# A change to a kernel

A Trainium2 kernel in raw Bass. Each change is traced through the code before it is run; then its result is given, and at the end why.

## The inputs

The reference program's inputs, by name, type and shape:

~~~text
x: float32 [64, 128, 256]
ctx_1024: float32 [64, 128, 256]
g_xattn: float32 [2]
g_ffn: float32 [2]
L0_ffn_w1: float32 [1024, 256]
L0_ffn_conv_w: float32 [1024, 1, 3]
L0_ffn_conv_b: float32 [1024]
L0_ffn_w2: float32 [256, 1024]
L1_xattn_Wq: float32 [256, 256]
L1_xattn_Wk: float32 [256, 256]
L1_xattn_Wv: float32 [256, 256]
L1_ffn_gate_weight: float32 [8, 256]
L1_ffn_e_score_correction_bias: float32 [8]
L1_ffn_gate_proj: float32 [8, 128, 256]
L1_ffn_up_proj: float32 [8, 128, 256]
L1_ffn_down_proj: float32 [8, 256, 128]
~~~

## The kernel

This version passes the check below. Parts that the changes do not touch are left out, as marked.

~~~python
from contextlib import ExitStack
import concourse.bass as bass
from concourse import mybir
F32 = mybir.dt.float32
F16 = mybir.dt.float16
ALU = mybir.AluOpType
ACT = mybir.ActivationFunctionType
AX = mybir.AxisListType
P = 128
TILES = 64
D = 256
DC = D // P
# ... lines 13 to 20 left out
HID = 1024
HC = HID // P
GT = 4
GROUPS = TILES // GT
GW = GT * P
# ... lines 26 to 28 left out
WS = 32.0
XS = 64.0
LN_EPS = 1e-5
MAGIC = 12582912.0
def reach(engine, semaphore, value):
    if isinstance(value, int) and value <= 0:
        return
    engine.wait_ge(semaphore, value)
# ... lines 37 to 46 left out
def inside(t, count):
    return not isinstance(t, int) or 0 <= t < count
# ... lines 49 to 92 left out
def deviation_stage(nc, m, sem, name, start_loads=None):
# ... lines 94 to 123 left out
def projection_weights(nc, io, m, w_hi, w_lo, psum, make_spread, sem):
    with ExitStack() as ctx:
        raw = ctx.enter_context(nc.sbuf_tensor("proj_raw", [P, 3, DC, D], F32))
        hi = ctx.enter_context(nc.sbuf_tensor("proj_hi", [P, 3, DC, D], F16))
        lo = ctx.enter_context(nc.sbuf_tensor("proj_lo", [P, 3, DC, D], F16))
        loaded, hi_ok, lo_ok, turned, copied = (sem(f"proj_{n}") for n in ("loaded", "hi_ok", "lo_ok", "turned", "copied"))
# ... lines 130 to 135 left out
        def _(dve):
# ... lines 137 to 139 left out
            for n in range(4):
                dve.wait_ge(turned, n + 1)
                dst = (w_hi, w_lo)[n // 2][:, n % 2, :]
# ... lines 143 to 152 left out
        def _(pe):
            for n in range(4):
                pe.wait_ge((hi_ok, lo_ok)[n // 2], 1)
                reach(pe, copied, n - 1)
                src = (hi, lo)[n // 2]
# ... lines 158 to 167 left out
def attention_stage(nc, io, m, layer, sem_scope):
    L = layer
    scale = WS if layer else 1.0
# ... lines 171 to 173 left out
    with ExitStack() as ctx:
        held = []
        ctx.callback(recycle, nc, held)
        def sem(name):
            held.append(nc.alloc_semaphore(f"a{layer}_{name}"))
            return held[-1]
        def sb(name, shape, dt):
            return ctx.enter_context(nc.sbuf_tensor(f"a{layer}_{name}", shape, dt))
        def bank(name, dt=F32):
            return ctx.enter_context(nc.psum_tensor(f"a{layer}_{name}", [P, 2048 // (4 if dt == F32 else 2)], dt))
        turn = [bank("turn0", F16), bank("turn1", F16)]
# ... lines 185 to 212 left out
        normed = sb("normed", [P, 2, D], F32)
# ... lines 214 to 222 left out
        if layer:
            split = sb("split", [P, 2, 4, D], F16)
# ... lines 225 to 230 left out
        values_ok, evicted, out_ok, rsum_ok, out_read, fin_ok = (sem(n) for n in (
# ... lines 232 to 251 left out
        with nc.Block() as block:
# ... lines 253 to 261 left out
            def _(pe):
# ... lines 263 to 266 left out
                def do_scores(t, u, g, after_turn):
# ... lines 268 to 273 left out
                    for k in range(HG):
                        h, half = head_of(g, k)
# ... lines 276 to 279 left out
                def do_scores_t(t, u, g):
# ... lines 281 to 283 left out
                    for k in range(HG):
                        h, half = head_of(g, k)
                        r = SLOT * half
                        dst = score_t[g % 2][:, k * P:(k + 1) * P]
# ... lines 288 to 376 left out
            def _(dve):
                def take_max(t, g):
                    reach(dve, scores_ok, t * NG + (g + 1))
                    nc.vector.tensor_reduce(maxes[:, g * HG:(g + 1) * HG],
                                            score[g % len(score)][:, :].rearrange("p (h k) -> p h k", h=HG),
                                            AX.X, ALU.max).then_inc(max_ok, 1)
                def step(i, u):
# ... lines 384 to 386 left out
                    if run_exps:
                        reach(dve, m_turn, i - (EL - 1))
                        nc.vector.tensor_copy(neg_max_t[:, uE % 2, :], score[-1][:, :].bitcast(F16)[:, 0:P]).then_inc(m_copied, 1)
                    if run_front:
# ... lines 391 to 396 left out
                        nc.vector.tensor_scalar(normed[:, u % 2, :], m.x[:, i, :], m.mean[:, bass.ds(i, 1)], m.rstd[:, bass.ds(i, 1)],
                                                ALU.subtract, ALU.mult).then_inc(nf_ok, 1)
# ... lines 399 to 401 left out
                    if layer and inside(i - 2, TILES):
                        reach(dve, kh_ok, i - 1)
                        nc.vector.scalar_tensor_tensor(out=k_stack[:, (u - 2) % 2, :, 1, :], in0=heads(kv_ps[:, 0:D]), scalar=0.0,
                                                       in1=k_stack[:, (u - 2) % 2, :, 0, :], op0=ALU.max, op1=ALU.subtract).then_inc(kl_ok, 1)
                        reach(dve, values_ok, i - 5)
                        nc.vector.tensor_scalar(v_pad[:, (u - 2) % VR, :, 0:DH], heads(kv_ps[:, D:2 * D]), 0.0, gate[:, 0:1],
                                                ALU.max, ALU.mult).then_inc(v_ok, 1)
                    if run_project:
                        reach(dve, qh_ok, i)
                        nc.vector.scalar_tensor_tensor(out=q_stack[:, (u - 1) % 2, :, 2, :], in0=heads(q_ps[:, 0:D]), scalar=0.0,
                                                       in1=q_stack[:, (u - 1) % 2, :, 0, :], op0=ALU.max, op1=ALU.subtract).then_inc(ql_ok, 1)
                    if run_scores:
                        take_max(i - SL, 1)
                    if run_fin:
# ... lines 416 to 418 left out
                        nc.vector.reciprocal(rsum[:, :], sums[:, :, DH]).then_inc(rsum_ok, 1)
                    if run_turn:
                        reach(dve, q_turn, i - (TL - 1))
                        nc.vector.tensor_copy(q_turned[:, uT % 4, :, :], turn[0][:, :].rearrange("p (n k) -> p n k", k=P)).then_inc(q_copied, 1)
                    if run_fin:
                        reach(dve, rsum_ok, t + 1)
                        reach(dve, fin_ok, t - 1)
                        nc.vector.tensor_tensor(mixed[:, uF % 2, :].rearrange("p (n r d) -> p r n d", r=2, d=DH),
                                                out[:, :].rearrange("p (r n d) -> p r n d", r=2, d=VW)[:, :, :, 0:DH],
                                                rsum[:, :].rearrange("p (r n) -> p r n", r=2)[:, :, :, None].broadcast_to([P, 2, PAIRS, DH]),
                                                ALU.mult).then_inc(out_read, 1)
                    if run_scores:
                        take_max(i - SL, 2)
                    if run_scores:
                        take_max(i - SL, 3)
                        reach(dve, max_ok, (i - SL) * NG + NG)
                        nc.vector.tensor_scalar(neg_max[:, uS % 2, :, 0:PAIRS].rearrange("p r (a k) -> p r a k", k=HG),
                                                maxes[:, :].rearrange("p (a r k) -> p r a k", r=2, k=HG), -1.0 / (scale * scale), None,
                                                ALU.mult).then_inc(neg_ok, 1)
                    if layer and run_front:
                        reach(dve, s_turn, i + 1)
                        nc.vector.tensor_copy(split_t[:, u % 2, :, :], turn[0][:, :].rearrange("p (n k) -> p n k", k=P)).then_inc(s_copied, 1)
                    if inside(i - last_lag, TILES):
                        t = i - last_lag
                        reach(dve, fin_ok, t + 1)
# ... lines 444 to 446 left out
            def _(act):
                nc.scalar.preload_act_table(ACT.Exp)
                def do_exp(t, u, g):
# ... lines 450 to 452 left out
                    nc.scalar.activation(exp32[:, u % 2, g, :], score_t[g % 2][:, :], ACT.Exp, scale=DH ** -0.5 / (scale * scale)).then_inc(exp_ok, 1)
                def step(i, u):
# ... lines 455 to 459 left out
                    if inside(i, TILES):
                        if layer:
                            reach(act, s_turn, i - 1)
                            nc.scalar.activation(split[:, u % 2, 1, :], m.ctx[:, i, :], ACT.Copy).then_inc(ch_ok, 1)
                        else:
                            reach(act, k_turn, i - 1)
                            nc.scalar.activation(k_stack[:, u % KR, :, 0:3:2, :], twice(m.ctx[:, i, :]), ACT.Copy).then_inc(kh_ok, 1)
                    if layer and inside(i - 1, TILES):
                        reach(act, q_proj, i)
                        reach(act, k_turn, i - 2)
                        nc.scalar.activation(q_stack[:, (u - 1) % 2, :, 0:2, :], twice(q_ps[:, 0:D]), ACT.Relu).then_inc(qh_ok, 1)
                    if run_exps:
                        do_exp(i - EL, uE, 0)
                    if inside(i, TILES):
                        reach(act, nf_ok, i + 1)
                        if layer:
                            nc.scalar.activation(split[:, u % 2, 0, :], normed[:, u % 2, :], ACT.Copy).then_inc(nh_ok, 1)
                        else:
                            reach(act, q_turn, i - 1)
                            nc.scalar.activation(q_stack[:, u % 2, :, 0:2, :], twice(normed[:, u % 2, :]), ACT.Copy).then_inc(qh_ok, 1)
                    if run_exps:
                        do_exp(i - EL, uE, 1)
                    if inside(i - TL, TILES):
                        reach(act, k_turn, i - (TL - 1))
                        nc.scalar.activation(k_turned[:, (u - TL) % 4, :, :], turn[1][:, :].rearrange("p (n k) -> p n k", k=P), ACT.Copy).then_inc(k_copied, 1)
                    if run_exps:
                        do_exp(i - EL, uE, 2)
                    if layer and inside(i - 1, TILES):
                        reach(act, kv_proj, i)
                        nc.scalar.activation(k_stack[:, (u - 1) % 2, :, 0:3:2, :], twice(kv_ps[:, 0:D]), ACT.Relu).then_inc(kh_ok, 1)
                    if run_exps:
                        do_exp(i - EL, uE, 3)
                    if inside(i - VL, TILES):
                        t = i - VL
                        reach(act, values_ok, t + 1)
                        reach(act, out_ok, t)
                        nc.scalar.activation(out_t_sb[:].rearrange("p n k -> p (n k)"), out_t[:, :], ACT.Copy).then_inc(evicted, 1)
                run_steps(act, step, UNROLL, head, TILES, last_lag)
            @block.gpsimd
            def _(pool):
                def step(i, u):
                    if inside(i, TILES):
                        if layer:
                            reach(pool, ch_ok, i + 1)
                            nc.gpsimd.tensor_tensor(split[:, u % 2, 3, :], m.ctx[:, i, :], split[:, u % 2, 1, :],
                                                    ALU.subtract).then_inc(cl_ok, 1)
                        else:
                            reach(pool, kh_ok, i + 1)
                            nc.gpsimd.tensor_tensor(k_stack[:, u % KR, :, 1, :], heads(m.ctx[:, i, :]), k_stack[:, u % KR, :, 0, :],
                                                    ALU.subtract).then_inc(kl_ok, 1)
                            nc.gpsimd.tensor_tensor(v_pad[:, u % VR, :, 0:DH], heads(m.ctx[:, i, :]),
                                                    gate[:, 0:1, None].broadcast_to([P, HEADS, DH]), ALU.mult).then_inc(v_ok, 1)
                            reach(pool, qh_ok, i + 1)
                            nc.gpsimd.tensor_tensor(q_stack[:, u % 2, :, 2, :], heads(normed[:, u % 2, :]), q_stack[:, u % 2, :, 0, :],
                                                    ALU.subtract).then_inc(ql_ok, 1)
                    if layer and inside(i, TILES):
                        reach(pool, nh_ok, i + 1)
                        nc.gpsimd.tensor_tensor(split[:, u % 2, 2, :], normed[:, u % 2, :], split[:, u % 2, 0, :],
                                                ALU.subtract).then_inc(nl_ok, 1)
                    if inside(i - FL, TILES):
                        t = i - FL
                        reach(pool, out_read, t + 1)
                        nc.gpsimd.tensor_tensor(m.x[:, t, :], m.x[:, t, :], mixed[:, (u - FL) % 2, :], ALU.add).then_inc(fin_ok, 1)
                run_steps(pool, step, UNROLL, head, TILES, last_lag)
def bitnet_stage(nc, io, m):
    lag, head = 3, 4
    with ExitStack() as ctx:
        def sem(name):
            return ctx.enter_context(nc.semaphore(f"b_{name}"))
        def sb(name, shape, dt=F32):
# ... lines 530 to 539 stand in the diff
        conv_b = sb("conv_b", [P, HC])
# ... lines 541 to 550 stand in the diff
                "w_in", "taps_in", "rows_ok", "total_ok", "chain", "turned", "copied", "w1_in"))
            def start_loads(sp):
                sp.dma_start(raw[0][:].rearrange("p (c d) -> p c d", c=HC), io["L0_ffn_w1"].rearrange("(c p) d -> p c d", p=P)).then_inc(w1_in, 16)
                sp.dma_start(raw[1][:].rearrange("p (c d) -> p c d", c=DC), io["L0_ffn_w2"].rearrange("(c p) d -> p c d", p=P)).then_inc(w_in, 16)
                with nc.allow_non_contiguous_dma(reason="small"):
                    sp.dma_start(taps[:], io["L0_ffn_conv_w"].rearrange("(c p) a k -> p c (a k)", p=P)).then_inc(taps_in, 16)
                    sp.dma_start(conv_b[:], io["L0_ffn_conv_b"].rearrange("(c p) -> p c", p=P)).then_inc(taps_in, 16)
            deviation_stage(nc, m, sem, "deviation", start_loads)
            block = prep.enter_context(nc.Block())
# ... lines 560 to 566 stand in the diff
                    for k in range(8):
# ... lines 568 to 574 stand in the diff
            def _(dve):
                step = [0]
                def then(instruction):
                    step[0] += 1
                    instruction.then_inc(chain, 1)
                    dve.wait_ge(chain, step[0])
                dve.wait_ge(w1_in, 16)
                nc.vector.tensor_reduce(rows[:, 0:1], raw[0][:], AX.X, ALU.add, apply_absolute_value=True).then_inc(rows_ok, 1)
# ... lines 583 to 589 stand in the diff
                    then(nc.vector.tensor_scalar(scaled[n][:], scaled[n][:], MAGIC, 1.0, ALU.subtract, ALU.min))
# ... lines 591 to 624 stand in the diff
                def first_product(t, u, c):
                    if c == 0:
                        reach(pe, t_copied, 2 * t + 2)
                    reach(pe, tap_r, t * HC + (c - 1))
                    for d in range(DC):
                        for part in range(2):
                            last = nc.tensor.matmul(hid[c % 2][:, :], w1t[:, d, c * P:(c + 1) * P],
                                                    x_turned[:, d, part, :, :].rearrange("p t k -> p (t k)"),
                                                    start=(d == 0 and part == 0), stop=(d == DC - 1 and part == 1))
                    last.then_inc(hid_ok, 1)
                def second_product(t, half):
# ... lines 636 to 675 stand in the diff
                def convolve(t, u, c):
                    reach(dve, tap_l, t * HC + (c + 1))
# ... lines 678 to 811 stand in the diff
            def _(pool):
                def step(j, u):
                    for c in range(HC):
                        if inside(j - 1, GROUPS):
                            n = (j - 1) * HC + c
                            reach(pool, tap_l, n + 1)
                            reach(pool, tap_r, n + 1)
# ... lines 819 to 829 stand in the diff
        for c in range(DC):
            sp.dma_start(m.router_raw[:, c, :], io["L1_ffn_gate_weight"][:, c * P:(c + 1) * P].rearrange("e p -> p e")).then_inc(m.expert_loaded[3], 16)
    sp.dma_start(m.router_bias[:], io["L1_ffn_e_score_correction_bias"].rearrange("(a n) -> a n", a=1).broadcast_to([P, EXPERTS])).then_inc(m.expert_loaded[3], 16)
    for n, name in enumerate(("L1_ffn_gate_proj", "L1_ffn_up_proj")):
        sp.dma_start(m.expert_raw[n], io[name].rearrange("e i d -> i e d")).then_inc(m.expert_loaded[n], 16)
    down = io["L1_ffn_down_proj"].rearrange("e (c p) i -> c p e i", p=P)
    for c in range(DC):
        sp.dma_start(m.expert_raw[2][:, :, c * P:(c + 1) * P], down[c]).then_inc(m.expert_loaded[2], 16)
    for n, count in enumerate((16, 16, 32, 48)):
        sp.wait_ge(m.expert_loaded[n], count)
def expert_stage(nc, io, m):
    lag, head = 2, 2
    with ExitStack() as ctx:
        def sem(name):
            return ctx.enter_context(nc.semaphore(f"e_{name}"))
        def sb(name, shape, dt=F32):
            return ctx.enter_context(nc.sbuf_tensor(f"e_{name}", shape, dt))
        def bank(name, dt=F32):
            return ctx.enter_context(nc.psum_tensor(f"e_{name}", [P, 2048 // (4 if dt == F32 else 2)], dt))
        turn = [bank("turn0", F16), bank("turn1", F16)]
        gate_ps, up_ps, weight_ps, route_ps = (bank(n) for n in ("gate_ps", "up_ps", "weight_ps", "route_ps"))
        out = [bank("out0"), bank("out1")]
        wt = {name: sb(f"{name}_t", [P, 2, DC, EXPERTS * P], F16) for name in ("gate", "up")}
        down_t = sb("down_t", [P, 2, EXPERTS, D], F16)
        router = sb("router", [P, 2, DC, EXPERTS], F16)
        bias = m.router_bias
        select = sb("select", [4 * EXPERTS, EXPERTS, P], F16)
        before4 = sb("before4", [P, EGROUPS, EGROUPS])
        before8 = sb("before8", [P, EXPERTS, EXPERTS])
        res_gate = sb("res_gate", [P, 1])
        with ExitStack() as prep:
            raw, raw_r, loaded = m.expert_raw, m.router_raw, m.expert_loaded
            hi = [prep.enter_context(nc.sbuf_tensor(f"e_hi{n}", [P, EXPERTS, D], F16)) for n in range(3)]
            lo = [prep.enter_context(nc.sbuf_tensor(f"e_lo{n}", [P, EXPERTS, D], F16)) for n in range(3)]
            turn_lo = [bank[:, :].bitcast(F16) for bank in out]
            hi_made, lo_made, hi_turned, lo_turned, hi_copied, lo_copied, const_ok, route_ok = (sem(n) for n in (
                "hi_made", "lo_made", "hi_turned", "lo_turned", "hi_copied", "lo_copied", "const_ok", "route_ok"))
            def turned_to(n, part, c):
                if n < 2:
                    return wt[("gate", "up")[n]][:, part, c, :], lambda ap: ap
                return down_t[:, part, :, c * P:(c + 1) * P], lambda ap: ap.rearrange("p (e k) -> p e k", k=P)
# ... lines 871 to 888 left out
            def _(act):
                for n in range(4):
                    if n < 3:
                        act.wait_ge(loaded[n], 16 if n < 2 else 32)
                        nc.scalar.activation(hi[n][:], raw[n], ACT.Copy, scale=WS).then_inc(hi_made, 1)
                    for c in range(DC if n else 0):
                        act.wait_ge(hi_turned, 2 * (n - 1) + c + 1)
                        dst, blocks = turned_to(n - 1, 0, c)
                        nc.scalar.activation(dst, blocks(turn[c][:, :]), ACT.Copy).then_inc(hi_copied, 1)
                act.wait_ge(hi_copied, 6)
            @block.vector
            def _(dve):
                for n in range(4):
                    if n < 3:
                        dve.wait_ge(loaded[n], 16 if n < 2 else 32)
                        dve.wait_ge(hi_made, n + 1)
                        nc.vector.scalar_tensor_tensor(out=lo[n][:], in0=raw[n], scalar=WS, in1=hi[n][:],
                                                       op0=ALU.mult, op1=ALU.subtract).then_inc(lo_made, 1)
                    for c in range(DC if n else 0):
                        dve.wait_ge(lo_turned, 2 * (n - 1) + c + 1)
                        dst, blocks = turned_to(n - 1, 1, c)
                        nc.vector.tensor_copy(dst, blocks(turn_lo[c])).then_inc(lo_copied, 1)
                    if n == 0:
# ... lines 912 to 914 left out
                        nc.vector.tensor_tensor(router[:, 1, :, :], raw_r[:], router[:, 0, :, :], ALU.subtract).then_inc(route_ok, 1)
                        nc.vector.tensor_scalar(res_gate[:], m.tanh_gates[:, 3:4], 1.0 / WS, None, ALU.mult).then_inc(route_ok, 1)
# ... lines 917 to 919 left out
            def _(pe):
                for n in range(3):
                    for part, (made, turned, copied, dst, src) in enumerate((
                            (hi_made, hi_turned, hi_copied, turn, hi), (lo_made, lo_turned, lo_copied, turn_lo, lo))):
                        pe.wait_ge(made, n + 1)
                        for c in range(DC):
                            reach(pe, copied, 2 * n + c - 1)
                            for e in range(EXPERTS):
                                last = nc.tensor.transpose(dst[c][:, e * P:(e + 1) * P], src[n][:, e, c * P:(c + 1) * P], m.ident16[:, :])
                            last.then_inc(turned, 1)
        normed = sb("normed", [P, GT, D])
        n_parts = sb("n_parts", [P, 2, GT, D], F16)
        n_turned = sb("n_turned", [P, 2, DC, 2, GT, P], F16)
# ... lines 933 to 945 left out
        (norm_ok, hi_ok, lo_ok, t_turn, t_copied, logits_ok, score_ok, chain, w_ok, w_turn, w_copied, gate_ok, up_ok, weight_ok,
         sig_ok, act1_ok, act2_ok, act3_ok, ahi_ok, alo_ok, down_ok, out_ok, fin_ok, stored, w_zero) = (sem(n) for n in (
# ... lines 948 to 951 left out
        with nc.Block() as block:
# ... lines 953 to 964 left out
            def _(pe):
# ... lines 966 to 973 left out
                def down(t, e):
# ... lines 975 to 978 left out
                    for k in range(GT):
                        dst = out[k // 2][:, (k % 2) * D:(k % 2 + 1) * D]
                        for s, (part, wpart) in enumerate(terms):
                            last = nc.tensor.matmul(dst, a_parts[:, e % 2, part, k * P:(k + 1) * P], down_t[:, wpart, e, :],
                                                    start=(e == 0 and s == 0 and k % 2 == 0), stop=(e == EXPERTS - 1 and s == 2),
                                                    skip_group_check=True)
# ... lines 985 to 1037 left out
            def _(dve):
# ... lines 1039 to 1052 left out
                def route(j, piece):
                    step = [(0, 7, 13)[piece]]
                    def then(instruction):
                        step[0] += 1
                        instruction.then_inc(chain, 1)
                        reach(dve, chain, j * CH + step[0])
# ... lines 1059 to 1157 left out
        def sb(name, shape, dt=F32):
            return ctx.enter_context(nc.sbuf_tensor(name, shape, dt))
        def sem(name):
            return ctx.enter_context(nc.semaphore(name))
        m.x = sb("x", [P, TILES, D])
        m.gates, m.tanh_gates = sb("gates", [P, 4]), sb("tanh_gates", [P, 4])
        m.ident32, m.ident16 = sb("ident32", [P, P]), sb("ident16", [P, P], F16)
        m.ones32 = sb("ones32", [P, P])
        m.stats = sb("stats", [P, TILES, 6])
        m.mean2 = sb("mean", [P, TILES])
        m.root = sb("root", [P, TILES])
        m.rstd2 = sb("rstd", [P, TILES])
        m.rstd, m.mean = m.rstd2[:, :], m.mean2[:, :]
# ... lines 1171 to 1176 left out
        m.rstd, m.mean = (v[:, :].rearrange("p (j k) -> p j k", k=GT) for v in (m.rstd2, m.mean2))
        bitnet_stage(nc, io, m)
        m.rstd, m.mean = m.rstd2[:, :], m.mean2[:, :]
        attention_stage(nc, io, m, 1, sem)
        deviation_stage(nc, m, sem, "dev3")
        m.rstd, m.mean = (v[:, :].rearrange("p (j k) -> p j k", k=GT) for v in (m.rstd2, m.mean2))
# ... lines 1183 to 1201 left out
~~~

## The check

Each version is built for the chip and then run in the instruction-level simulator with its race detector on. The run must end, and the outputs must be finite and agree with the reference within bounds. A version can fail by a data race, a semaphore race, a deadlock, NaN or inf, wrong values, a read of memory that it has not written, or a refusal by the build. The simulator fills memory that was never written with NaN and refuses most reads of bytes that still belong to an earlier tile.

## Change 1, to the kernel above

~~~diff
--- before.py
+++ after.py
@@ -530,10 +530,10 @@
             return ctx.enter_context(nc.sbuf_tensor(f"b_{name}", shape, dt))
         def bank(name, dt=F32):
             return ctx.enter_context(nc.psum_tensor(f"b_{name}", [P, 2048 // (4 if dt == F32 else 2)], dt))
-        turn = [bank("turn0", F16), bank("turn1", F16)]
+        turn = [bank("turn0", F16)]
         hid = [bank("hid0"), bank("hid1")]
         out = [bank("out0"), bank("out1")]
-        peaks, spread_ps = bank("peaks"), bank("spread_ps")
+        peaks, spread_ps = [bank("peaks0"), bank("peaks1")], bank("spread_ps")
         w1t = sb("w1t", [P, DC, HID], F16)
         w2t = sb("w2t", [P, HC, D], F16)
         taps = sb("taps", [P, HC, 3])
@@ -541,10 +541,13 @@
         weight_mean = sb("weight_mean", [P, 2])
         in_back = sb("in_back", [P, 1])
         out_back = sb("out_back", [P, 1])
+        neg_mean = sb("neg_mean", [P, GROUPS, GT])
+        magic = sb("magic", [P, 1])
         with ExitStack() as prep:
             raw = [prep.enter_context(nc.sbuf_tensor(f"b_raw{n}", [P, 2048], F32)) for n in range(2)]
             scaled = [prep.enter_context(nc.sbuf_tensor(f"b_scaled{n}", [P, 2048], F32)) for n in range(2)]
             tern = [prep.enter_context(nc.sbuf_tensor(f"b_tern{n}", [P, 2048], F16)) for n in range(2)]
+            turn_w = [bank[:, :].bitcast(F16) for bank in hid]
             rows = prep.enter_context(nc.sbuf_tensor("b_rows", [P, 2], F32))
             inverse = prep.enter_context(nc.sbuf_tensor("b_inverse", [P, 2], F32))
             w_in, taps_in, rows_ok, total_ok, chain, turned, copied, w1_in = (sem(n) for n in (
@@ -560,7 +563,7 @@
             @block.tensor
             def _(pe):
                 pe.wait_ge(rows_ok, 2)
-                nc.tensor.matmul(peaks[:, 0:2], m.ones32[:, :], rows[:, :], start=True, stop=True).then_inc(total_ok, 1)
+                nc.tensor.matmul(spread_ps[:, 0:2], m.ones32[:, :], rows[:, :], start=True, stop=True).then_inc(total_ok, 1)
                 pe.wait_ge(chain, 13)
                 for n in range(4):
                     reach(pe, copied, n - 1)
@@ -568,7 +571,7 @@
                         q = (n % 2) * 8 + k
                         a, b = (q % HC, q // HC) if n < 2 else (q % DC, q // DC)
                         width = D if n < 2 else HID
-                        last = nc.tensor.transpose(turn[n % 2][:, k * P:(k + 1) * P],
+                        last = nc.tensor.transpose(turn_w[n % 2][:, k * P:(k + 1) * P],
                                                    tern[n // 2][:, a * width + b * P:a * width + (b + 1) * P], m.ident16[:, :])
                     last.then_inc(turned, 1)
             @block.vector
@@ -583,7 +586,7 @@
                 dve.wait_ge(w_in, 16)
                 nc.vector.tensor_reduce(rows[:, 1:2], raw[1][:], AX.X, ALU.add, apply_absolute_value=True).then_inc(rows_ok, 1)
                 dve.wait_ge(total_ok, 1)
-                then(nc.vector.tensor_scalar(weight_mean[:], peaks[:, 0:2], 1.0 / (HID * D), 1e-5, ALU.mult, ALU.max))
+                then(nc.vector.tensor_scalar(weight_mean[:], spread_ps[:, 0:2], 1.0 / (HID * D), 1e-5, ALU.mult, ALU.max))
                 then(nc.vector.reciprocal(inverse[:], weight_mean[:]))
                 for n in range(2):
                     then(nc.vector.tensor_scalar(scaled[n][:], raw[n][:], inverse[:, n:n + 1], MAGIC, ALU.mult, ALU.add))
@@ -591,34 +594,38 @@
                     then(nc.vector.tensor_scalar(tern[n][:], scaled[n][:], -1.0, None, ALU.max))
                 dve.wait_ge(taps_in, 32)
                 then(nc.vector.tensor_scalar(taps[:], taps[:], 1.0 / XS, None, ALU.mult))
-                then(nc.vector.tensor_scalar(in_back[:], weight_mean[:, 0:1], XS / 127.0, None, ALU.mult))
-                then(nc.vector.tensor_scalar(out_back[:], weight_mean[:, 1:2], 1.0 / 127.0, m.tanh_gates[:, 2:3], ALU.mult, ALU.mult))
+                then(nc.vector.tensor_scalar(in_back[:], weight_mean[:, 0:1], XS, None, ALU.mult))
+                then(nc.vector.tensor_scalar(out_back[:], weight_mean[:, 1:2], m.tanh_gates[:, 2:3], None, ALU.mult))
+                then(nc.vector.tensor_scalar(neg_mean[:], m.mean, -1.0, None, ALU.mult))
+                then(nc.vector.memset(magic[:], MAGIC))
                 then(nc.vector.memset(rows[:], 0.0))
                 then(nc.vector.memset(inverse[:], 0.0))
                 for n in range(4):
                     dve.wait_ge(turned, n + 1)
                     dst = w1t[:, n % 2, :] if n < 2 else w2t[:, 4 * (n % 2):4 * (n % 2) + 4, :].rearrange("p c d -> p (c d)")
-                    nc.vector.tensor_copy(dst, turn[n % 2][:, :]).then_inc(copied, 1)
+                    nc.vector.tensor_copy(dst, turn_w[n % 2][:, :]).then_inc(copied, 1)
                 dve.wait_ge(copied, 4)
-        normed = sb("normed", [P, GT, D])
+        centred = sb("centred", [P, GT, D])
         x_parts = sb("x_parts", [P, 2, GT, D], F16)
+        x_ints = x_parts[:, 1, :, :]
         x_turned = sb("x_turned", [P, DC, 2, GT, P], F16)
         peak_in, scale_in, back_in = sb("peak_in", [P, GT]), sb("scale_in", [P, GT]), sb("back_in", [P, GT])
         peak_mid, scale_mid, back_mid = sb("peak_mid", [P, GT]), sb("scale_mid", [P, GT]), sb("back_mid", [P, 2, GT])
         shifted = sb("shifted", [P, 2, GW])
         hidden = sb("hidden", [P, 2, HC, GW])
-        peak_t, peak_half = sb("peak_t", [P, GW]), sb("peak_half", [P, GW])
-        scales = sb("scales", [P, GW])
-        diagonal = sb("diagonal", [P, GT, P])
+        chunk_peaks = sb("chunk_peaks", [P, HC, GT])
+        scales = sb("scales", [P, 2, GW])
         ints = sb("ints", [P, HC, GW], F16)
-        POOL_CHUNKS = 4
-        ROUND_ORDER = (4, 5, 0, 6, 1, 7, 2, 3)
-        SPREAD_AT = 3
-        scales_ok, pool_mult = sem("scales_ok"), sem("pool_mult")
-        (norm_ok, in_ok, deq_ok, hi_ok, lo_ok, t_turn, t_copied, hid_ok, tap_r, tap_l, conv_ok, hidden_ok,
-         peak_ok, peak_turn, mid_ok, diag_ok, spread_ok, mult_ok, ints_ok, out_ok, fin_ok) = (sem(n) for n in (
-             "norm_ok", "in_ok", "deq_ok", "hi_ok", "lo_ok", "t_turn", "t_copied", "hid_ok", "tap_r", "tap_l", "conv_ok",
-             "hidden_ok", "peak_ok", "peak_turn", "mid_ok", "diag_ok", "spread_ok", "mult_ok", "ints_ok", "out_ok", "fin_ok"))
+        (cent_ok, in_ok, scaled_ok, xint_ok, hi_ok, lo_ok, t_turn, t_copied, hid_ok, tap_r, tap_l, conv_ok, hidden_ok,
+         peak_turn, peak_ok, mid_ok, spread_ok, scales_ok, mult_ok, ints_ok, half_ok, fin_ok) = (sem(n) for n in (
+             "cent_ok", "in_ok", "scaled_ok", "xint_ok", "hi_ok", "lo_ok", "t_turn", "t_copied", "hid_ok", "tap_r", "tap_l", "conv_ok",
+             "hidden_ok", "peak_turn", "peak_ok", "mid_ok", "spread_ok", "scales_ok", "mult_ok", "ints_ok", "half_ok", "fin_ok"))
+        IN, MID = 5, 3
+        def slot_of(j, c, shift):
+            n = c - shift
+            return (j - 2, 0, n) if n >= 0 else (j - 3, 1, n + HC)
+        def turned_at(j, c):
+            return (j - 1, 1, c - 2) if c >= 2 else (j - 2, 0, c - 2 + HC)
         with nc.Block() as block:
             @block.tensor
             def _(pe):
@@ -636,40 +643,45 @@
                     reach(pe, ints_ok, t * HC + (half + 1) * HC // 2)
                     if half == 0:
                         reach(pe, fin_ok, t)
-                    for n in range(half * HC // 2, (half + 1) * HC // 2):
-                        c = ROUND_ORDER[n]
+                    for c in range(half * HC // 2, (half + 1) * HC // 2):
                         for k in range(GT):
                             last = nc.tensor.matmul(out[k // 2][:, (k % 2) * D:(k % 2 + 1) * D], ints[:, c, k * P:(k + 1) * P], w2t[:, c, :],
-                                                    start=(n == 0 and k % 2 == 0), stop=(n == HC - 1), skip_group_check=True)
-                    if half == 1:
-                        last.then_inc(out_ok, 1)
+                                                    start=(c == 0 and k % 2 == 0), stop=(c == HC - 1), skip_group_check=True)
+                    last.then_inc(half_ok, 1)
+                def turn_hidden(t, u, c):
+                    reach(pe, hidden_ok, t * HC + (c + 1))
+                    reach(pe, peak_ok, t * HC + (c - 1))
+                    for k in range(GT):
+                        last = nc.tensor.transpose(peaks[c % 2][:, k * P:(k + 1) * P], hidden[:, u % 2, c, k * P:(k + 1) * P], m.ident32[:, :])
+                    last.then_inc(peak_turn, 1)
                 def step(j, u):
                     for c in range(HC):
                         if inside(j - 1, GROUPS):
                             first_product(j - 1, u - 1, c)
-                        if c == 1 and inside(j - 2, GROUPS):
-                            reach(pe, peak_ok, (j - 2) * 3 + 3)
+                        if c == 0 and inside(j - 3, GROUPS):
+                            second_product(j - 3, 0)
+                        t, back, n = turned_at(j, c)
+                        if inside(t, GROUPS):
+                            turn_hidden(t, u - back, n)
+                        if c == 4 and inside(j - 2, GROUPS):
+                            reach(pe, mid_ok, (j - 2) * MID + MID)
+                            reach(pe, scales_ok, j - 2)
                             for k in range(GT):
-                                last = nc.tensor.transpose(peaks[:, k * P:(k + 1) * P], peak_t[:, k * P:(k + 1) * P], m.ident32[:, :])
-                            last.then_inc(peak_turn, 1)
-                        if c == 1 and inside(j - 3, GROUPS):
+                                last = nc.tensor.matmul(spread_ps[:, k * P:(k + 1) * P], scale_mid[:, k:k + 1].broadcast_to([P, P]),
+                                                        m.ident32[:, :], start=True, stop=True)
+                            last.then_inc(spread_ok, 1)
+                        if c == 6 and inside(j - 3, GROUPS):
                             second_product(j - 3, 1)
-                        if c == SPREAD_AT and inside(j - 2, GROUPS):
-                            reach(pe, diag_ok, j - 1)
-                            nc.tensor.matmul(spread_ps[:, :], m.ones32[:, :], diagonal[:].rearrange("p t k -> p (t k)"),
-                                             start=True, stop=True).then_inc(spread_ok, 1)
                     if inside(j, GROUPS):
                         reach(pe, hi_ok, j + 1)
                         reach(pe, lo_ok, j + 1)
                         for d in range(DC):
-                            reach(pe, t_copied, 2 * j + (d - 1))
+                            reach(pe, t_copied, 2 * j + d)
                             for part in range(2):
                                 for k in range(GT):
                                     n = part * GT + k
-                                    last = nc.tensor.transpose(turn[d][:, n * P:(n + 1) * P], x_parts[:, part, k, d * P:(d + 1) * P], m.ident16[:, :])
+                                    last = nc.tensor.transpose(turn[0][:, n * P:(n + 1) * P], x_parts[:, part, k, d * P:(d + 1) * P], m.ident16[:, :])
                             last.then_inc(t_turn, 1)
-                    if inside(j - 2, GROUPS):
-                        second_product(j - 2, 0)
                 run_steps(pe, step, 2, head, GROUPS, lag)
             @block.vector
             def _(dve):
@@ -678,134 +690,122 @@
                     dst = hidden[:, u % 2, c, :].rearrange("p (t k) -> p t k", k=P)[:, :, 0:P - 1]
                     nc.vector.scalar_tensor_tensor(out=dst, in0=hid[c % 2][:, :].rearrange("p (t k) -> p t k", k=P)[:, :, 1:P],
                                                    scalar=taps[:, c, 2:3], in1=dst, op0=ALU.mult, op1=ALU.add).then_inc(tap_r, 1)
-                def largest(t, u, half):
-                    last = half == 1
-                    reach(dve, hidden_ok, t * HC + (HC if last else HC // 2))
-                    dst = peak_half if last else peak_t
-                    src = hidden[:, u % 2, half * HC // 2:(half + 1) * HC // 2, :].rearrange("p c k -> p k c")
-                    nc.vector.tensor_reduce(dst[:, :], src, AX.X, ALU.max, apply_absolute_value=True).then_inc(peak_ok, 1)
-                    if last:
-                        reach(dve, peak_ok, t * 3 + 2)
-                        nc.vector.tensor_tensor(peak_t[:, :], peak_t[:, :], peak_half[:, :], ALU.max).then_inc(peak_ok, 1)
-                def rescale(t, u, c):
-                    if c == POOL_CHUNKS:
-                        reach(dve, scales_ok, t + 1)
-                    nc.vector.tensor_tensor(hidden[:, u % 2, c, :], hidden[:, u % 2, c, :], scales[:, :], ALU.mult).then_inc(mult_ok, 1)
                 def round_hidden(t, u, n):
-                    c = ROUND_ORDER[n]
-                    if c < POOL_CHUNKS:
-                        reach(dve, pool_mult, t * POOL_CHUNKS + (c + 1))
-                    else:
-                        reach(dve, mult_ok, t * (HC - POOL_CHUNKS) + (c - POOL_CHUNKS + 1))
-                    if n == 0:
-                        reach(dve, out_ok, t)
-                    nc.vector.tensor_scalar(ints[:, c, :], hidden[:, u % 2, c, :], MAGIC, MAGIC, ALU.add, ALU.subtract).then_inc(ints_ok, 1)
+                    reach(dve, mult_ok, t * HC + (n + 1))
+                    if n % (HC // 2) == 0:
+                        reach(dve, half_ok, 2 * t - 1 + 2 * n // HC)
+                    nc.vector.scalar_tensor_tensor(out=ints[:, n, :], in0=hidden[:, u % 2, n, :], scalar=MAGIC,
+                                                   in1=magic[:, 0:1].broadcast_to([P, GW]), op0=ALU.add, op1=ALU.subtract).then_inc(ints_ok, 1)
+                def largest(t, u, c):
+                    reach(dve, peak_turn, t * HC + (c + 1))
+                    if c == 0:
+                        reach(dve, mid_ok, t * MID)
+                    nc.vector.tensor_reduce(chunk_peaks[:, c, :], peaks[c % 2][:, :].rearrange("p (t k) -> p t k", k=P), AX.X, ALU.max,
+                                            apply_absolute_value=True).then_inc(peak_ok, 1)
                 def token_scales(t, u):
-                    reach(dve, peak_turn, t + 1)
-                    nc.vector.tensor_reduce(peak_mid[:], peaks[:, :].rearrange("p (t k) -> p t k", k=P), AX.X, ALU.max).then_inc(mid_ok, 1)
-                    reach(dve, mid_ok, t * 4 + 1)
-                    nc.vector.tensor_scalar(peak_mid[:], peak_mid[:], 1e-5, None, ALU.max).then_inc(mid_ok, 1)
-                    reach(dve, mid_ok, t * 4 + 2)
+                    reach(dve, peak_ok, (t + 1) * HC)
+                    reach(dve, spread_ok, t)
+                    nc.vector.tensor_reduce(peak_mid[:], chunk_peaks[:].rearrange("p c t -> p t c"), AX.X, ALU.max).then_inc(mid_ok, 1)
+                    reach(dve, mid_ok, t * MID + 1)
+                    nc.vector.tensor_scalar(peak_mid[:], peak_mid[:], 1e-5, 1.0 / 127.0, ALU.max, ALU.mult).then_inc(mid_ok, 1)
+                    reach(dve, mid_ok, t * MID + 2)
                     nc.vector.reciprocal(scale_mid[:], peak_mid[:]).then_inc(mid_ok, 1)
                     nc.vector.tensor_scalar(back_mid[:, u % 2, :], peak_mid[:], out_back[:, 0:1], None, ALU.mult)
-                    reach(dve, mid_ok, t * 4 + 3)
-                    nc.vector.tensor_scalar(scale_mid[:], scale_mid[:], 127.0, None, ALU.mult).then_inc(mid_ok, 1)
-                    reach(dve, mid_ok, t * 4 + 4)
-                    for k in range(GT):
-                        last = nc.vector.tensor_scalar(diagonal[:, k, :], m.ident32[:, :], scale_mid[:, k:k + 1], None, ALU.mult)
-                    last.then_inc(diag_ok, 1)
-                def quantise(j, part):
-                    if part == 0:
-                        reach(dve, lo_ok, j)
-                        for k in range(GT):
-                            last = nc.vector.tensor_scalar(normed[:, k, :], m.x[:, j * GT + k, :], m.mean[:, j, k:k + 1],
-                                                           m.rstd[:, j, k:k + 1], ALU.subtract, ALU.mult)
-                        last.then_inc(norm_ok, 1)
-                    if part == 1:
-                        reach(dve, norm_ok, j + 1)
-                        nc.vector.tensor_reduce(peak_in[:], normed[:], AX.X, ALU.max, apply_absolute_value=True).then_inc(in_ok, 1)
-                    if part == 2:
-                        reach(dve, in_ok, j * 4 + 1)
-                        nc.vector.tensor_scalar(peak_in[:], peak_in[:], 1e-5, None, ALU.max).then_inc(in_ok, 1)
-                        reach(dve, in_ok, j * 4 + 2)
-                        nc.vector.reciprocal(scale_in[:], peak_in[:]).then_inc(in_ok, 1)
-                        nc.vector.tensor_scalar(back_in[:], peak_in[:], in_back[:, 0:1], None, ALU.mult)
-                        reach(dve, in_ok, j * 4 + 3)
-                        nc.vector.tensor_scalar(scale_in[:], scale_in[:], 127.0, None, ALU.mult).then_inc(in_ok, 1)
-                    if part == 3:
-                        reach(dve, in_ok, j * 4 + 4)
-                        for k in range(GT):
-                            last = nc.vector.tensor_scalar(normed[:, k, :], normed[:, k, :], scale_in[:, k:k + 1], MAGIC, ALU.mult, ALU.add)
-                        last.then_inc(deq_ok, 1)
-                    if part == 4:
-                        reach(dve, deq_ok, j * 2 + 1)
-                        for k in range(GT):
-                            last = nc.vector.tensor_scalar(normed[:, k, :], normed[:, k, :], MAGIC, back_in[:, k:k + 1], ALU.subtract, ALU.mult)
-                        last.then_inc(deq_ok, 1)
+                def input_scales(j):
+                    reach(dve, cent_ok, j + 1)
+                    nc.vector.tensor_reduce(peak_in[:], centred[:], AX.X, ALU.max, apply_absolute_value=True).then_inc(in_ok, 1)
+                    reach(dve, in_ok, j * IN + 1)
+                    nc.vector.tensor_tensor(peak_in[:], peak_in[:], m.rstd[:, j, :], ALU.mult).then_inc(in_ok, 1)
+                    reach(dve, in_ok, j * IN + 2)
+                    nc.vector.tensor_scalar(peak_in[:], peak_in[:], 1e-5, 1.0 / 127.0, ALU.max, ALU.mult).then_inc(in_ok, 1)
+                    reach(dve, in_ok, j * IN + 3)
+                    nc.vector.reciprocal(scale_in[:], peak_in[:]).then_inc(in_ok, 1)
+                    reach(dve, hi_ok, j)
+                    nc.vector.tensor_scalar(back_in[:], peak_in[:], in_back[:, 0:1], None, ALU.mult)
+                    reach(dve, in_ok, j * IN + 4)
+                    nc.vector.tensor_tensor(scale_in[:], scale_in[:], m.rstd[:, j, :], ALU.mult).then_inc(in_ok, 1)
                 def step(j, u):
-                    for c in range(HC + 2):
-                        if c < HC and inside(j - 1, GROUPS):
+                    for c in range(HC):
+                        if inside(j - 1, GROUPS):
                             convolve(j - 1, u - 1, c)
-                        if c == 1 and inside(j - 3, GROUPS):
+                        t, back, n = slot_of(j, c, 5)
+                        if inside(t, GROUPS):
+                            round_hidden(t, u - back, n)
+                        t, back, n = turned_at(j, c)
+                        if inside(t, GROUPS):
+                            largest(t, u - back, n)
+                        if c == 1 and inside(j, GROUPS):
+                            input_scales(j)
+                        if c == 2 and inside(j - 2, GROUPS):
+                            token_scales(j - 2, u)
+                        if c == 3 and inside(j, GROUPS):
+                            reach(dve, scaled_ok, j + 1)
+                            reach(dve, t_turn, 2 * j)
+                            nc.vector.tensor_scalar(x_ints, centred[:], MAGIC, MAGIC, ALU.add, ALU.subtract).then_inc(xint_ok, 1)
+                        if c == 4 and inside(j, GROUPS):
+                            reach(dve, hi_ok, j + 1)
+                            for k in range(GT):
+                                last = nc.vector.scalar_tensor_tensor(out=x_parts[:, 1, k, :], in0=x_ints[:, k, :], scalar=back_in[:, k:k + 1],
+                                                                      in1=x_parts[:, 0, k, :], op0=ALU.mult, op1=ALU.subtract)
+                            last.then_inc(lo_ok, 1)
+                        if c == 6 and inside(j - 3, GROUPS):
                             t = j - 3
-                            reach(dve, out_ok, t + 1)
+                            reach(dve, half_ok, 2 * t + 2)
                             for k in range(GT):
                                 x = m.x[:, t * GT + k, :]
                                 last = nc.vector.scalar_tensor_tensor(out=x, in0=out[k // 2][:, (k % 2) * D:(k % 2 + 1) * D],
                                                                       scalar=back_mid[:, (u - 3) % 2, k:k + 1], in1=x, op0=ALU.mult, op1=ALU.add)
                             last.then_inc(fin_ok, 1)
-                        if c == 1 and inside(j - 2, GROUPS):
-                            token_scales(j - 2, u)
-                        if c == 2 and inside(j - 3, GROUPS):
+                        if c == 7 and inside(j - 3, GROUPS):
                             reach(dve, fin_ok, j - 2)
-                        if c in (0, 2, 3, 4, 5) and inside(j, GROUPS):
-                            quantise(j, (0, 2, 3, 4, 5).index(c))
-                        if c == 2 and inside(j - 3, GROUPS):
                             for k in range(GT):
                                 nc.vector.bn_stats(m.stats[:, (j - 3) * GT + k, :], m.x[:, (j - 3) * GT + k, :])
-                        if inside(j - 2, GROUPS):
-                            if 5 <= c < 5 + HC - POOL_CHUNKS:
-                                rescale(j - 2, u - 2, c - 5 + POOL_CHUNKS)
-                            for n in {6: (0, 1), 7: (2, 3), 8: (4, 5), 9: (6, 7)}.get(c, ()):
-                                round_hidden(j - 2, u - 2, n)
-                        if c == 7 and inside(j, GROUPS):
-                            reach(dve, hi_ok, j + 1)
-                            nc.vector.tensor_tensor(x_parts[:, 1, :, :], normed[:], x_parts[:, 0, :, :], ALU.subtract).then_inc(lo_ok, 1)
-                        if c in (HC - 1, HC + 1) and inside(j - 1, GROUPS):
-                            largest(j - 1, u - 1, int(c > HC))
                 run_steps(dve, step, 2, head, GROUPS, lag)
             @block.scalar
             def _(act):
                 nc.scalar.preload_act_table(ACT.Silu)
-                def split(j):
-                    reach(act, deq_ok, j * 2 + 2)
-                    reach(act, t_turn, 2 * j)
-                    nc.scalar.activation(x_parts[:, 0, :, :], normed[:], ACT.Copy).then_inc(hi_ok, 1)
+                def silu(t, u, c):
+                    reach(act, conv_ok, t * HC + (c + 1))
+                    nc.scalar.activation(hidden[:, u % 2, c, :], hidden[:, u % 2, c, :], ACT.Silu).then_inc(hidden_ok, 1)
                 def step(j, u):
-                    for c in range(HC + 3):
-                        if c < HC and inside(j - 1, GROUPS):
-                            n = (j - 1) * HC + c
+                    for c in range(HC):
+                        if inside(j - 1, GROUPS):
+                            t = j - 1
+                            n = t * HC + c
+                            src = hid[c % 2]
                             reach(act, hid_ok, n + 1)
-                            if c == 0:
-                                reach(act, ints_ok, (j - 2) * HC)
+                            reach(act, ints_ok, (t - 2) * HC + (c + 1))
+                            nc.scalar.activation(hidden[:, (u - 1) % 2, c, :], src[:, :], ACT.Identity, scale=taps[:, c, 1:2],
+                                                 bias=conv_b[:, c:c + 1])
                             reach(act, conv_ok, n - 1)
-                            nc.scalar.activation(hidden[:, (u - 1) % 2, c, :], hid[c % 2][:, :], ACT.Identity, scale=taps[:, c, 1:2],
-                                                 bias=conv_b[:, c:c + 1])
-                            nc.scalar.activation(shifted[:, c % 2, :], hid[c % 2][:, :], ACT.Copy, scale=taps[:, c, 0:1]).then_inc(tap_l, 1)
-                        if c == SPREAD_AT and inside(j - 2, GROUPS):
+                            nc.scalar.activation(shifted[:, c % 2, :], src[:, :], ACT.Copy, scale=taps[:, c, 0:1]).then_inc(tap_l, 1)
+                        if c == 0 and inside(j - 2, GROUPS):
+                            silu(j - 2, u, HC - 1)
+                        if c >= 1 and inside(j - 1, GROUPS):
+                            silu(j - 1, u - 1, c - 1)
+                        if c == 0 and inside(j, GROUPS):
+                            reach(act, xint_ok, j)
+                            for k in range(GT):
+                                last = nc.scalar.activation(centred[:, k, :], m.x[:, j * GT + k, :], ACT.Identity, bias=neg_mean[:, j, k:k + 1])
+                            last.then_inc(cent_ok, 1)
+                        if c == 2 and inside(j, GROUPS):
+                            reach(act, in_ok, j * IN + IN)
+                            for k in range(GT):
+                                last = nc.scalar.activation(centred[:, k, :], centred[:, k, :], ACT.Copy, scale=scale_in[:, k:k + 1])
+                            last.then_inc(scaled_ok, 1)
+                        if c == 3 and inside(j - 2, GROUPS):
                             reach(act, spread_ok, j - 1)
-                            reach(act, ints_ok, (j - 2) * HC)
-                            nc.scalar.activation(scales[:, :], spread_ps[:, :], ACT.Copy).then_inc(scales_ok, 1)
-                        if c == 7 and inside(j, GROUPS):
-                            split(j)
-                        if c >= 3 and inside(j - 1, GROUPS):
-                            n = (j - 1) * HC + c - 3
-                            reach(act, conv_ok, n + 1)
-                            nc.scalar.activation(hidden[:, (u - 1) % 2, c - 3, :], hidden[:, (u - 1) % 2, c - 3, :], ACT.Silu).then_inc(hidden_ok, 1)
-                    if inside(j, GROUPS):
-                        for d in range(DC):
+                            nc.scalar.activation(scales[:, u % 2, :], spread_ps[:, :], ACT.Copy).then_inc(scales_ok, 1)
+                        if c == 3 and inside(j, GROUPS):
+                            reach(act, xint_ok, j + 1)
+                            reach(act, t_turn, 2 * j)
+                            for k in range(GT):
+                                last = nc.scalar.activation(x_parts[:, 0, k, :], x_ints[:, k, :], ACT.Copy, scale=back_in[:, k:k + 1])
+                            last.then_inc(hi_ok, 1)
+                        if c in (6, 7) and inside(j, GROUPS):
+                            d = c - 6
                             reach(act, t_turn, 2 * j + (d + 1))
-                            nc.scalar.activation(x_turned[:, d, :, :, :], turn[d][:, :].rearrange("p (a t k) -> p a t k", a=2, t=GT),
+                            nc.scalar.activation(x_turned[:, d, :, :, :], turn[0][:, :].rearrange("p (a t k) -> p a t k", a=2, t=GT),
                                                  ACT.Copy).then_inc(t_copied, 1)
                 run_steps(act, step, 2, head, GROUPS, lag)
             @block.gpsimd
@@ -819,11 +819,12 @@
                             dst = hidden[:, (u - 1) % 2, c, :].rearrange("p (t k) -> p t k", k=P)[:, :, 1:P]
                             nc.gpsimd.tensor_tensor(dst, dst, shifted[:, c % 2, :].rearrange("p (t k) -> p t k", k=P)[:, :, 0:P - 1],
                                                     ALU.add).then_inc(conv_ok, 1)
-                        if 4 <= c < 4 + POOL_CHUNKS and inside(j - 2, GROUPS):
-                            if c == 4:
-                                reach(pool, scales_ok, j - 1)
-                            nc.gpsimd.tensor_tensor(hidden[:, (u - 2) % 2, c - 4, :], hidden[:, (u - 2) % 2, c - 4, :], scales[:, :],
-                                                    ALU.mult).then_inc(pool_mult, 1)
+                        t, back, n = slot_of(j, c, 4)
+                        if inside(t, GROUPS):
+                            if n == 0:
+                                reach(pool, scales_ok, t + 1)
+                            h = hidden[:, (u - back) % 2, n, :]
+                            nc.gpsimd.tensor_tensor(h, h, scales[:, (u - back) % 2, :], ALU.mult).then_inc(mult_ok, 1)
                 run_steps(pool, step, 2, head, GROUPS, lag)
 def load_experts(nc, sp, io, m):
     with nc.allow_non_contiguous_dma(reason="small"):
~~~

### Trace

1. Inventory of the diff, in order.
 - PSUM: `turn` drops to one bank and `peaks` becomes two banks.
 - New SBUF: `neg_mean`, `magic`, and `turn_w`, an F16 view of `hid`.
 - Prep: the row-sum matmul goes to `spread_ps`, and the weight transposes go to `turn_w`. `in_back` and `out_back` lose 1/127, and two `then` steps are added.
 - Buffers: `normed` becomes `centred`, and `x_ints` aliases `x_parts[:, 1]`. `chunk_peaks` is added and `scales` is doubled. `diagonal`, `peak_t` and `peak_half` go.
 - Semaphores: `cent_ok`, `scaled_ok`, `xint_ok` and `half_ok` are new, with `IN, MID = 5, 3`, `slot_of` and `turned_at`.
 - PE: `turn_hidden` runs per chunk, the spread is done by four matmuls, the second products move, and the x transposes share `turn[0]`.
 - DVE: `round_hidden`, `largest`, `token_scales`, `input_scales` and a new step order.
 - ACT: centring, scaling, the hi part, and silu one chunk behind.
 - Pool: all eight chunks are multiplied by `scales`.

2. Banks: 1 turn + 2 hid + 2 out + 2 peaks + 1 spread_ps = 8. The Trainium skill's PSUM page gives eight banks per partition, so they fit. In SBUF, `diagonal` (2 KiB) and `peak_t` with `peak_half` (4 KiB) leave, while `scales` adds 2 KiB and the rest is under 1 KiB. Space shrinks.

3. Does `pe.wait_ge(chain, 13)` still cover `tern`? Steps 1 and 2 are the mean and inverse, and 3 to 8 are the two ternary triples. `taps` is 9, `in_back` 10, `out_back` 11, `neg_mean` 12 and `magic` 13, with the memsets at 14 and 15. `tern` is complete at 8. `rows` is cleared at 14, after DVE has waited `total_ok`. Both uses close. `hid` as a transpose target is guarded by `turned` and `copied`, and DVE ends prep on `copied` 4.

4. Arithmetic: `peak_in` becomes max(peak·rstd, 1e-5)/127. Its reciprocal times rstd scales `centred` to the same integers, and `back_in` carries peak/127·weight_mean·XS. The removed 1/127 is therefore restored, and `mid` works likewise. Integers up to 127 are exact in F16. `magic` holds 12582912 before use.

5. Input path, j=0: ACT slot 0 writes `centred` and raises `cent_ok` to 1. DVE slot 1 raises `in_ok` through 1, 2, 3, 4, 5, which equals `IN`. ACT slot 2 scales, DVE slot 3 rounds, ACT slot 3 writes the hi part, and DVE slot 4 writes the lo part. PE then transposes d=0 into `turn[0]`; d=1 waits `t_copied` 1, and ACT slot 6 provides it. At j=1, can `back_in` be overwritten under a reader? ACT's read is covered by `hi_ok` 1. DVE's own lo read comes before `lo_ok`, the transposes, `t_copied`, the first product and `tap_l`, which DVE waits for in slot 0. It is closed.

6. Hidden path, j=1, t=0: DVE convolves 0, 1, 2 and so on. `turned_at(1, 2)` gives (0, 1, 0), so `largest(0, ., 0)` runs in slot 2. Its `mid_ok` value is 0·3 = 0, and `reach` returns at once. PE `turn_hidden(0, n)` waits `hidden_ok` n+1, which ACT's `silu` raises in slot n+1. The bank guard `peak_ok` n-1 protects the chunk two back. By slot 7, chunks 0 to 5 are reduced and `peak_ok` is 6. ACT's copy in slot 6 comes after silu(0, 5), which PE needs before its x transposes. No cycle exists in this step.

7. Step j=2 on DVE. Slot 0: `turned_at(2, 0)` is (0, 0, 6), so `largest` reduces chunk 6 of group 0. Slot 1: chunk 7, and `peak_ok` reaches 8. Slot 2: `slot_of(2, 2, 5)` gives group -1, so there is no rounding. Then `turned_at(2, 2)` gives (1, 1, 0), so `largest(1, u - 1, 0)` is called.

8. What does that call wait for? First `peak_turn` ≥ 1·8+1 = 9. PE supplies this: its slot-2 transpose of group 1 chunk 0 needs `hidden_ok` 9, from ACT's silu(1, 0), and `peak_ok` 7, which is present. Next comes `if c == 0: reach(dve, mid_ok, t * MID)`, with t = 1 and `MID` = 3. The wait is `mid_ok` ≥ 3.

9. Who raises `mid_ok`? Only the three instructions in `token_scales`: the reduce, the max/mult and the reciprocal, all issued by DVE. So far none has run, because `token_scales(j - 2, u)` first becomes inside at j=2. Its call is `if c == 2 and inside(j - 2, GROUPS): token_scales(j - 2, u)`, printed after the `largest` call in the same slot body. At j=2, slot 2, the order on the DVE stream is therefore wait `mid_ok` ≥ 3, then the code that would raise it from 0 to 3. Could the value be met earlier? Step 1 has inside(-1, 16) false and contributes none. Could another engine pass it? PE only waits on `mid_ok`, before its spread in slot 4.

10. Is the wait skipped by `reach`? The value 3 is an integer above zero, so `engine.wait_ge` is issued. If the step value were a loop variable, it would also be issued. Every later step repeats the form: `largest(j-1, ., 0)` wants 3(j-1), while only 3(j-2) has been raised. The instruction stream is in order, so nothing behind the wait can run. ACT then stops for want of DVE results and PE stops too.

11. Remaining places, briefly. Pool multiplies after `scales_ok`, which follows every chunk transpose through `mid_ok` and the spread. ACT overwrites `hidden` only after `ints_ok` (t-2)·8+c+1. `round_hidden` waits `half_ok` 2t-1 or 2t, matching the halves of `ints`. `scales` with two slots is rewritten after the earlier group's multiplications, through `ints_ok` and the hidden chain. None fails before step 9. The body of `run_steps` is left out, but it cannot change the order inside a slot.

12. Ranking: the self-wait in step 9 is certain on every schedule, in the third step of the bitnet loop. No earlier race or refusal was found in the printed lines. The forecast is that DVE waits for ever on `mid_ok` ≥ 3 and the run ends in a deadlock.

Verdict before the run: it deadlocks (chance of passing: 3 in 100).

### Result

The version deadlocked.

~~~text
DeadlockException: Deadlock detected!
simulate(): machine quiescent with 46 timeline(s) still parked — deadlock:
  core 0 I-4286: parked on SemWait { wait: SyncWait { sync_type: semaphore, id: 141, ant_name: Some("b_peak_ok"), wait_mode: sem_ge_imm, wait_value: Some(9), wait_reg: None }, receive_overhead_ns: 29 }
  core 0 I-5202: parked on SemWait { wait: SyncWait { sync_type: semaphore, id: 142, ant_name: Some("b_mid_ok"), wait_mode: sem_ge_imm, wait_value: Some(3), wait_reg: None }, receive_overhead_ns: 7 }
~~~

## Trying a fix

Step 9 found it: `b_mid_ok` at 3 is DVE's own wait in `largest(1, ., 0)`. `b_peak_ok` at 9 fits PE's `turn_hidden` for group 1, chunk 2, stalled behind it. A repair can issue `token_scales` before that slot's `largest`, keeping the guard on `chunk_peaks`.

~~~diff
--- before.py
+++ after.py
@@ -732,4 +732,6 @@
                         if inside(t, GROUPS):
                             round_hidden(t, u - back, n)
+                        if c == 2 and inside(j - 2, GROUPS):
+                            token_scales(j - 2, u)
                         t, back, n = turned_at(j, c)
                         if inside(t, GROUPS):
@@ -737,6 +739,4 @@
                         if c == 1 and inside(j, GROUPS):
                             input_scales(j)
-                        if c == 2 and inside(j - 2, GROUPS):
-                            token_scales(j - 2, u)
                         if c == 3 and inside(j, GROUPS):
                             reach(dve, scaled_ok, j + 1)
~~~

In slot 2, `token_scales(j - 2, u)` now raises `mid_ok` to 3(j-1) before `largest(j - 1, ., 0)` asks for that value. Its inputs are ready: slots 0 and 1 reduce chunks 6 and 7, and `spread_ok` j-2 comes from the previous step. PE's spread in slot 4 and ACT's wait in slot 3 form no new cycle. No buffer grows. A hidden race or build limit in the large change remains the main risk. Chance of passing: 88 in 100.

The patched version passed the check.

The run confirms that the moved call ends the deadlock and that the whole change then passes; the patched version was not run on a chip. The patch cures the fault: nothing of the change is lost, and the guard in `largest` stays. No overlap that the guard allowed goes, since the reduce into the one `chunk_peaks` had to follow the group reduce anyway. By the printed order, slot 1, after `largest`, would also serve (not run).

## Why change 1 failed

A wait can be met only by increments that are issued ahead of it on its own stream or by another engine. `token_scales` holds the only raisers, and it shares DVE's stream with the guard. Before the change `largest` had no such guard: its reduces waited for `hidden_ok`, and the one stage that waited for `mid_ok` raised each value before it asked for it. A chip would hang as well (not run): the code leaves no other incrementer, and the Trainium skill's hang guide names unsatisfiable semaphore waits as a cause.

The trace in hindsight. The forecast was right, and steps 8 and 9 decided it; both hold. Step 1 is wrong to list `turn_w` under new SBUF: it is a view of the two PSUM banks in `hid`, as step 3 treats it, and the finding does not depend on it. The result settles the doubt about an outside incrementer and the place of the stop at the third loop step. Step 11's closings, on `scales`, `half_ok` and `ints_ok`, concern code behind the hang, so the failing run does not test them; the patched version runs that code and passed the check. Step 10's form for later j was not reached, because the first such wait already stopped the run. Step 11 names the left-out body of `run_steps`, on which the finding does not rest.

To carry over. When a wait is added, such as a guard against overwriting a buffer before its previous consumer, check it at the first value that is not skipped: the increments that it needs from its own engine must be issued ahead of it, and those that it needs from other engines must not depend on anything behind it.
